# A change to a kernel

A Trainium2 kernel in Tile for eight cores. Each change is traced through the code before it is run; then its result is given, and at the end why.

## The inputs

From the reference program:

~~~python
kernel_name = 'mk_xattn_ffn_d1_seqx_r2_276421'
~~~

The reference program's inputs, by name, type and shape, before any split over the cores:

~~~text
x: bfloat16 [8, 1024, 512]
ctx_1024: bfloat16 [8, 1024, 512]
L0_xattn_Wq: bfloat16 [512, 512]
L0_xattn_bq: bfloat16 [512]
L0_xattn_Wk: bfloat16 [512, 512]
L0_xattn_bk: bfloat16 [512]
L0_xattn_Wv: bfloat16 [512, 512]
L0_xattn_bv: bfloat16 [512]
L0_xattn_Wo: bfloat16 [512, 512]
L0_xattn_bo: bfloat16 [512]
L0_ffn_expert_sel: bfloat16 [16, 512]
L0_ffn_keys: bfloat16 [16, 512, 128]
L0_ffn_values: bfloat16 [16, 128, 512]
L0_ffn_route_scale: bfloat16 [1]
~~~

## The kernel

This version passes the check below.

~~~python
import contextlib
import math
from concourse import bass, mybir
from concourse.libnrt import (PhysicalAddress, get_dma_mask_from_physical, logical_to_physical_core_id)
BF = mybir.dt.bfloat16
F32 = mybir.dt.float32
ALU = mybir.AluOpType
ACTF = mybir.ActivationFunctionType
ENG = mybir.EngineType
def input_shard_spec():
    b = ("core_a", "core_b", "hbm")
    return {"x": (b, None, None), "ctx_1024": (b, None, None)}
def kernel(tc, ins, outs):
    nc = tc.nc
    out = outs[0]
    pid = nc.sync.partition_id()
    NB, NH, HD = 8, 16, 32
    SC = 1.0 / math.sqrt(HD)
    xv = ins["x"][0].rearrange("(b p) d -> p b d", p=128)
    cv = ins["ctx_1024"][0].rearrange("(b p) d -> p b d", p=128)
    wv = {n: ins["L0_xattn_W" + n].rearrange("(c p) m -> p c m", p=128) for n in "qkvo"}
    keysv = ins["L0_ffn_keys"].rearrange("e (c p) h -> p e c h", p=128)
    valsv = ins["L0_ffn_values"].rearrange("e p d -> p e d")
    stage = [nc.dram_tensor(f"stage{c}", [7, 128, 512], BF) for c in range(NB)]
    gdr = [nc.dram_tensor(f"gdr{c}", [16, 256], BF) for c in range(4)]
    with contextlib.ExitStack() as es:
        cst = es.enter_context(tc.sbuf_pool(name="cst", bufs=1))
        wk = es.enter_context(tc.sbuf_pool(name="wk", bufs=2))
        fes = es.enter_context(contextlib.ExitStack())
        pool = {"p": fes.enter_context(tc.psum_pool(name="pf", bufs=1)), "n": 6}
        def k4(shape, name):
            return wk.tile(shape, BF, name=name, tag="k4", bufs=10)
        XT = cst.tile([128, NB, 512], BF, name="XT")
        xt = [XT[:, i, :] for i in range(NB)]
        xb = [cst.tile([128, 512], F32, name=f"xb{i}") for i in range(NB)]
        ctx = [k4([128, 4, 512], f"ctx{i}") for i in range(2)]
        W = {n: k4([128, 4, 512], f"W{n}") for n in "kqv"}
        W["o"] = cst.tile([128, 4, 512], BF, name="Wo")
        keys = cst.tile([128, 16, 4, 128], BF, name="keys")
        vals = cst.tile([128, 16, 512], BF, name="vals")
        brow = cst.tile([8, 128], BF, name="brow")
        bo_bc = cst.tile([128, 512], BF, name="bo_bc")
        bv_bc = cst.tile([128, 512], BF, name="bv_bc")
        rs_bf = cst.tile([128, 1], BF, name="rs_bf")
        sel = cst.tile([16, 512], BF, name="sel")
        es.enter_context(tc.manual_schedule(engines={ENG.PE, ENG.Activation, ENG.DVE, ENG.Pool, ENG.SP}))
        for q in range(2):
            nc.sync.dma_start(out=ctx[0][:, 2 * q:2 * q + 2], in_=cv[:, 2 * q:2 * q + 2, :])
        nc.scalar.dma_start(out=W["k"][:], in_=wv["k"])
        nc.sync.dma_start(out=XT[:, 0:4], in_=xv[:, 0:4, :])
        nc.scalar.dma_start(out=W["q"][:], in_=wv["q"])
        ident = cst.tile([128, 128], BF, name="ident")
        nc.gpsimd.memset(ident[:], 1.0)
        nc.gpsimd.affine_select(out=ident[:], in_=ident[:], pattern=[[-1, 128]], compare_op=ALU.is_equal, fill=0.0, base=0, channel_multiplier=1)
        nhalf = cst.tile([128, 1], F32, name="nhalf")
        nc.gpsimd.memset(nhalf[:], -0.5)
        for k, n in enumerate("qk"):
            nc.gpsimd.dma_start(out=brow[4 * k:4 * k + 4, :], in_=ins["L0_xattn_b" + n].rearrange("(c p) -> c p", p=128))
        nc.sync.dma_start(out=ctx[1][:], in_=cv[:, 4:8, :])
        nc.sync.dma_start(out=XT[:, 4:8], in_=xv[:, 4:8, :])
        nc.sync.dma_start(out=W["v"][:], in_=wv["v"])
        nc.gpsimd.dma_start(out=bv_bc[:], in_=ins["L0_xattn_bv"][:].partition_broadcast(128))
        nc.gpsimd.dma_start(out=sel[:], in_=ins["L0_ffn_expert_sel"][:, :])
        nc.gpsimd.dma_start(out=bo_bc[:], in_=ins["L0_xattn_bo"][:].partition_broadcast(128))
        nc.gpsimd.dma_start(out=rs_bf[:], in_=ins["L0_ffn_route_scale"][:].partition_broadcast(128))
        nc.sync.dma_start(out=W["o"][:], in_=wv["o"])
        for q in range(2):
            nc.sync.dma_start(out=keys[:, 8 * q:8 * q + 8], in_=keysv[:, 8 * q:8 * q + 8])
        for q in range(2):
            nc.sync.dma_start(out=vals[:, 8 * q:8 * q + 8], in_=valsv[:, 8 * q:8 * q + 8])
        def fp(shape, dt=F32, name="f"):
            return pool["p"].tile(shape, dt, name=name, tag="F", bufs=pool["n"])
        def ap_(shape, dt=F32, name="a"):
            return pool["p"].tile(shape, dt, name=name, tag="A", bufs=1)
        Vt = [cst.tile([128, NH, HD + 1], BF, name=f"V{j}") for j in range(NB)]
        for j in range(NB):
            nc.gpsimd.memset(Vt[j][:, :, HD:HD + 1], 1.0)
        QT = [cst.tile([128, 1024], BF, name=f"QT{m}") for m in range(4)]
        KT = [cst.tile([128, 1024], BF, name=f"KT{m}") for m in range(4)]
        def ln_stats(src):
            st = wk.tile([128, 6], F32, name="st", bufs=4)
            nc.vector.bn_stats(out=st[:], in_=src)
            mv = wk.tile([128, 2], F32, name="mv", bufs=4)
            nc.vector.bn_aggr(out=mv[:], in_=st[:])
            rstd = wk.tile([128, 1], F32, name="rstd", bufs=4)
            nc.vector.tensor_scalar(out=rstd[:], in0=mv[:, 1:2], scalar1=1e-5, scalar2=None, op0=ALU.add)
            nc.gpsimd.tensor_tensor(out=rstd[:], in0=rstd[:], in1=nhalf[:], op=ALU.pow)
            return mv, rstd
        def ln_apply(dst, src, mv, rstd):
            nc.vector.tensor_scalar(out=dst, in0=src, scalar1=mv[:, 0:1], scalar2=rstd[:], op0=ALU.subtract, op1=ALU.mult)
        def transp4(pt, src):
            for c in range(4):
                nc.tensor.transpose(pt[:, c, :], src[:, 128 * c:128 * c + 128], ident[:])
        bT = cst.tile([128, 8], F32, name="bT")
        def unit_tr(dst, src, eng):
            pt = fp([128, 4, 128], BF, "pt")
            transp4(pt, src)
            if eng == "a":
                return lambda: nc.scalar.copy(out=dst, in_=pt[:])
            return lambda: nc.vector.tensor_copy(out=dst, in_=pt[:])
        def unit_kq(T, w, bcol, src, m, hf, eng):
            p = fp([128, 512])
            for c in range(4):
                nc.tensor.matmul(p[:], W[w][:, c, 128 * m:128 * m + 128], src[:, c, :], start=(c == 0), stop=(c == 3))
            dst = T[m][:, 512 * hf:512 * hf + 512]
            if eng == "a":
                return lambda: nc.scalar.activation(out=dst, in_=p[:], func=ACTF.Identity, bias=bT[:, bcol + m:bcol + m + 1])
            return lambda: nc.vector.tensor_scalar(out=dst, in0=p[:], scalar1=bT[:, bcol + m:bcol + m + 1], scalar2=None, op0=ALU.add)
        def unit_v(cT, j):
            b = j % 4
            p = fp([128, 512])
            for c in range(4):
                nc.tensor.matmul(p[:], cT[:, c, 128 * b:128 * b + 128], W["v"][:, c, :], start=(c == 0), stop=(c == 3))
            return lambda: nc.vector.tensor_tensor(out=Vt[j][:, :, 0:HD], in0=p[:].rearrange("p (h d) -> p h d", d=HD), in1=bv_bc[:].rearrange("p (h d) -> p h d", d=HD), op=ALU.add)
        queue = []
        pend = []
        later = []
        def flush():
            while pend:
                pend.pop(0)()
        def F(n=1):
            for _ in range(n):
                if queue:
                    ev = queue.pop(0)()
                    ls = list(later)
                    later.clear()
                    flush()
                    for f in ls:
                        f()
                    pend.append(ev) if ev is not None else None
                else:
                    flush()
        cT = [None, None]
        xT = [None, None]
        mvr = {}
        for i in range(4):
            mvr[i] = ln_stats(xt[i])
        def xn_of(i):
            xn = wk.tile([128, 512], BF, name="xn", bufs=3)
            ln_apply(xn[:], xt[i], *mvr[i])
            return xn
        cT[0] = k4([128, 4, 512], "cT")
        xT[0] = k4([128, 4, 512], "xT")
        for b in range(4):
            queue.append(lambda b=b: unit_tr(cT[0][:, :, 128 * b:128 * b + 128], ctx[0][:, b, :], "a"))
        F(4)
        pb = ap_([128, 8], BF, "pb")
        nc.tensor.transpose(pb[:], brow[:], ident[0:8, 0:8])
        flush()
        nc.vector.tensor_copy(out=bT[:], in_=pb[:])
        for m in range(4):
            queue.append(lambda m=m: unit_kq(KT, "k", 4, cT[0], m, 0, "a"))
        for b in range(4):
            queue.append(lambda b=b: unit_tr(xT[0][:, :, 128 * b:128 * b + 128], xn_of(b), "v"))
        F(8)
        flush()
        cT[1] = k4([128, 4, 512], "cT")
        xT[1] = k4([128, 4, 512], "xT")
        for m in range(4):
            queue.append(lambda m=m: unit_kq(QT, "q", 0, xT[0], m, 0, "a"))
            queue.append(lambda b=m: unit_tr(cT[1][:, :, 128 * b:128 * b + 128], ctx[1][:, b, :], "a"))
        for i in range(4, 8):
            mvr[i] = ln_stats(xt[i])
        F(8)
        for b in range(4):
            queue.append(lambda b=b: unit_tr(xT[1][:, :, 128 * b:128 * b + 128], xn_of(4 + b), "v"))
        F(4)
        flush()
        psel = ap_([128, 4, 16], BF, "psel")
        for c in range(4):
            nc.tensor.transpose(psel[:, c, :], sel[:, 128 * c:128 * c + 128], ident[0:16, 0:16])
        selT = cst.tile([128, 4, 16], BF, name="selT")
        nc.vector.tensor_copy(out=selT[:], in_=psel[:])
        rs = cst.tile([128, 1], F32, name="rs")
        nc.vector.tensor_copy(out=rs[:], in_=rs_bf[:])
        fes.close()
        ps = es.enter_context(tc.psum_pool(name="ps", bufs=1))
        pool["p"], pool["n"] = ps, 2
        def add_xb(i):
            nc.gpsimd.tensor_tensor(out=xb[i][:], in0=xt[i], in1=bo_bc[:], op=ALU.add)
        for i in range(3):
            add_xb(i)
        def qv(j):
            queue.append(lambda: unit_v(cT[j // 4], j))
        def qk2(T, w, bc, src, m):
            queue.append(lambda: unit_kq(T, w, bc, src, m, 1, "v"))
        qv(0), qv(1)
        for m in range(4):
            qk2(QT, "q", 0, xT[1], m)
        qv(2)
        for m in range(4):
            qk2(KT, "k", 4, cT[1], m)
        for j in range(3, 8):
            qv(j)
        PT = {}
        def scores(j, g):
            if not 0 <= j < NB:
                return
            lo = 128 if j == 0 else 0
            hi = 256 if j == NB - 1 else 384
            q0 = 128 * (j - 1)
            s = ps.tile([128, 4, 512], F32, name="s", tag="S", bufs=1)
            for i in range(4):
                nc.tensor.matmul(s[:, i, lo:hi], KT[g][32 * i:32 * i + 32, 128 * j:128 * j + 128],
                                 QT[g][32 * i:32 * i + 32, q0 + lo:q0 + hi], start=True, stop=True,
                                 tile_position=(32 * i, 0))
            pt = wk.tile([128, 4, 384], BF, name="PT", bufs=15)
            nc.scalar.activation(out=pt[:, :, lo:hi], in_=s[:, :, lo:hi], func=ACTF.Exp, scale=SC)
            if j > 0:
                nc.gpsimd.affine_select(out=pt[:, :, 0:128], in_=pt[:, :, 0:128], pattern=[[0, 4], [1, 128]], compare_op=ALU.is_ge, fill=0.0, base=0, channel_multiplier=-1)
            if j < NB - 1:
                nc.gpsimd.affine_select(out=pt[:, :, 256:384], in_=pt[:, :, 256:384], pattern=[[0, 4], [-1, 128]], compare_op=ALU.is_ge, fill=0.0, base=0, channel_multiplier=1)
            PT[j, g] = pt
        st = {}
        def ok(b):
            return 0 <= b < NB
        def pv(b, h2):
            js = [j for j in (b - 1, b, b + 1) if ok(j)]
            o = ps.tile([128, 8, HD + 1], F32, name="o", tag="O", bufs=1)
            for k in range(8):
                h = 8 * h2 + k
                for j in js:
                    sl = 128 * (b - j + 1)
                    nc.tensor.matmul(o[:, k, :], PT[j, h // 4][:, h % 4, sl:sl + 128], Vt[j][:, h, :], start=(j == js[0]), stop=(j == js[-1]))
            st["o"] = o
        def norm(b, h2):
            o = st["o"]
            if h2 == 0:
                st["ao"] = wk.tile([128, 512], BF, name="ao", bufs=2)
            rc = wk.tile([128, 8, 1], F32, name="rc", bufs=2)
            nc.vector.reciprocal(out=rc[:], in_=o[:, :, HD:HD + 1])
            nc.vector.tensor_tensor(out=st["ao"][:, 256 * h2:256 * h2 + 256].rearrange("p (h d) -> p h d", d=HD), in0=o[:, :, 0:HD], in1=rc[:].to_broadcast([128, 8, HD]), op=ALU.mult)
        x2T = {}
        gT = {}
        gbc = {}
        def router(b, lg):
            ls = wk.tile([128, 16], F32, name="ls", bufs=2)
            nc.vector.tensor_copy(out=ls[:], in_=lg[:])
            ex = wk.tile([128, 16], F32, name="ex", bufs=2)
            nc.scalar.activation(out=ex[:], in_=lg[:], func=ACTF.Exp, scale=-1.0)
            m8 = wk.tile([128, 8], F32, name="m8", bufs=2)
            nc.vector.max(out=m8[:], in_=ls[:])
            nc.vector.tensor_scalar(out=ex[:], in0=ex[:], scalar1=1.0, scalar2=None, op0=ALU.add)
            sg = wk.tile([128, 16], F32, name="sg", bufs=2)
            nc.vector.reciprocal(out=sg[:], in_=ex[:])
            gs = wk.tile([128, 16], F32, name="gs", bufs=2)
            sm = wk.tile([128, 1], F32, name="sm", bufs=2)
            nc.vector.scalar_tensor_tensor(out=gs[:], in0=ls[:], scalar=m8[:, 3:4], in1=sg[:], op0=ALU.is_ge, op1=ALU.mult, accum_out=sm[:])
            rr = wk.tile([128, 1], F32, name="rr", bufs=2)
            nc.vector.tensor_scalar(out=rr[:], in0=sm[:], scalar1=1e-9, scalar2=None, op0=ALU.max)
            nc.vector.reciprocal(out=rr[:], in_=rr[:])
            gb = wk.tile([128, 16], BF, name="gb", bufs=2)
            nc.vector.tensor_scalar(out=gb[:], in0=gs[:], scalar1=rr[:], scalar2=rs[:], op0=ALU.mult, op1=ALU.mult)
            return gb
        cc = es.enter_context(tc.collective(replica_groups=[list(range(8))], shared_outs=[s[:] for s in stage], sems=NB))
        def send(c):
            for arm in tc.SwitchCoreId([ENG.Pool], n=128):
                lg = arm.logical
                r = lg % 8
                dst = logical_to_physical_core_id(lg - r, arm.node_id_4, trn_type="TRN2")
                me = arm.pa.phys
                if r != 0:
                    mask = get_dma_mask_from_physical(me, dst)
                    pa = PhysicalAddress.from_phys(dst)
                    cc.remote_dma(stage[c][r - 1], xt[c], remote_sem=cc.sems[c], pid=pa.pnc, routing_id=pa.rid, dma_engine_mask=mask)
                else:
                    cc.wait_entry_barrier(synchronizes=[stage[c][:]])
                    n = sum(bin(get_dma_mask_from_physical(logical_to_physical_core_id(lg + q, arm.node_id_4, trn_type="TRN2"), me)).count("1") for q in range(1, 8))
                    cc.wait_inc(cc.sems[c], n, acquire=[stage[c][:]])
        def store(cs):
            with tc.If(pid == 0):
                for c in cs:
                    nc.sync.dma_start(out=out[0, 128 * c:128 * c + 128, :], in_=xt[c])
                    nc.sync.dma_start(out=out[1:8, 128 * c:128 * c + 128, :], in_=stage[c][:])
        stores = []
        sent = {}
        def flush_stores(s):
            ready = [c for c in stores if sent.setdefault(c, s) < s]
            if ready:
                store(ready)
                for c in ready:
                    stores.remove(c)
        def queue_ffn(c):
            hT = [None, None]
            def f1(k):
                if k % 4 == 0:
                    hT[k // 4] = k4([128, 8, 256], "hT")
                p = fp([128, 2, 256])
                for u in range(2):
                    for cc_ in range(4):
                        nc.tensor.matmul(p[:, u, :], keys[:, 2 * k + u, cc_, :], x2T[c][:, cc_, :], start=(cc_ == 0), stop=(cc_ == 3))
                kk = 2 * (k % 4)
                h = hT[k // 4]
                g = gbc[c][k // 4]
                return lambda: nc.vector.scalar_tensor_tensor(out=h[:, kk:kk + 2, :], in0=p[:], scalar=0.0, in1=g[:, kk:kk + 2, :], op0=ALU.max, op1=ALU.mult)
            hold = {}
            def f2(b, k):
                i = 2 * c + b
                if k == 0:
                    hold[b] = fp([128, 512])
                p = hold[b]
                for e in range(4 * k, 4 * k + 4):
                    nc.tensor.matmul(p[:], hT[e // 8][:, e % 8, 128 * b:128 * b + 128], vals[:, e, :], start=(e == 0), stop=(e == 15))
                if k < 3:
                    return None
                def ev():
                    nc.vector.tensor_tensor(out=xt[i], in0=p[:], in1=xb[i][:], op=ALU.add)
                    later.append(lambda: send(i))
                    stores.append(i)
                return ev
            for k in range(8):
                queue.append(lambda k=k: f1(k))
            for b in range(2):
                for k in range(4):
                    queue.append(lambda b=b, k=k: f2(b, k))
        def slot(s, nf):
            b = s - 2
            a = s - 3
            flush()
            scores(s, 0)
            if ok(b):
                pv(b, 0)
            if ok(a):
                xn = wk.tile([128, 512], BF, name="xn", bufs=3)
                ln_apply(xn[:], xb[a][:], *st.pop("ln"))
                c = a // 2
                if a % 2 == 0:
                    x2T[c] = wk.tile([128, 4, 256], BF, name="x2T", bufs=3)
                    gT[c] = wk.tile([16, 256], BF, name="gT", bufs=2)
            F(nf[0])
            if ok(b):
                norm(b, 0)
            scores(s, 1)
            if ok(b):
                pv(b, 1)
            if ok(a):
                pt = ap_([128, 4, 128], BF, "pt")
                transp4(pt, xn)
            F(nf[1])
            if ok(a):
                nc.vector.tensor_copy(out=x2T[c][:, :, 128 * (a % 2):128 * (a % 2) + 128], in_=pt[:])
            if ok(b):
                norm(b, 1)
            scores(s, 2)
            if ok(a):
                lg = ap_([128, 16], F32, "lg")
                for cc_ in range(4):
                    nc.tensor.matmul(lg[:], x2T[c][:, cc_, 128 * (a % 2):128 * (a % 2) + 128], selT[:, cc_, :], start=(cc_ == 0), stop=(cc_ == 3))
            F(nf[2])
            if ok(a):
                gb = router(a, lg)
            if ok(b):
                pt = ap_([128, 4, 128], BF, "pt")
                transp4(pt, st["ao"])
                aoT = wk.tile([128, 4, 128], BF, name="aoT", bufs=2)
                nc.scalar.copy(out=aoT[:], in_=pt[:])
            scores(s, 3)
            F(nf[3])
            if ok(a):
                pg = ap_([16, 128], BF, "pg")
                nc.tensor.transpose(pg[:], gb[:], ident[:])
                nc.vector.tensor_copy(out=gT[c][:, 128 * (a % 2):128 * (a % 2) + 128], in_=pg[:])
                if a % 2 == 1:
                    nc.sync.dma_start(out=gdr[c][:], in_=gT[c][:])
                    gbc[c] = []
                    for q in range(2):
                        t = k4([128, 8, 256], "gbc")
                        nc.sync.dma_start(out=t[:], in_=gdr[c][8 * q:8 * q + 8, :].partition_broadcast(128))
                        gbc[c].append(t)
                    queue_ffn(c)
            if ok(b):
                p = ap_([128, 512])
                for cc_ in range(4):
                    nc.tensor.matmul(p[:], aoT[:, cc_, :], W["o"][:, cc_, :], start=(cc_ == 0), stop=(cc_ == 3))
            F(nf[4])
            if ok(b):
                nc.vector.tensor_tensor(out=xb[b][:], in0=p[:], in1=xb[b][:], op=ALU.add)
                st["ln"] = ln_stats(xb[b][:])
        for s in range(NB + 3):
            if s < 3:
                slot(s, [1, 1, 1, 1, 0])
            elif s < 5:
                slot(s, [1, 1, 0, 0, 0])
            else:
                slot(s, [1, 2, 2, 2, 1])
            if s in (1, 2, 3, 4, 5):
                add_xb(s + 2)
            flush_stores(s)
        k = 0
        while queue:
            F(1)
            k += 1
            if k % 4 == 0:
                flush_stores(100 + k)
        flush()
        for f in later:
            f()
        for c in list(stores):
            store([c])
~~~

## The check

Each version is built for the chip and then run in the instruction-level simulator with its race detector on. The run must end, and the outputs must be finite and agree with the reference within bounds. A version can fail by a data race, a semaphore race, a deadlock, NaN or inf, wrong values, a read of memory that it has not written, or a refusal by the build. The simulator fills memory that was never written with NaN and refuses most reads of bytes that still belong to an earlier tile. Tile gives a tile its slot at its first write; tiles of one tag take their slots in the order in which the code first writes them, while other ready work may be reordered; a deadlock over slots is found when the kernel is built.

## Change 1, to the kernel above

~~~diff
--- before.py
+++ after.py
@@ -29,11 +29,11 @@
         fes = es.enter_context(contextlib.ExitStack())
         pool = {"p": fes.enter_context(tc.psum_pool(name="pf", bufs=1)), "n": 6}
         def k4(shape, name):
-            return wk.tile(shape, BF, name=name, tag="k4", bufs=10)
+            return wk.tile(shape, BF, name=name, tag="k4", bufs=9)
         XT = cst.tile([128, NB, 512], BF, name="XT")
         xt = [XT[:, i, :] for i in range(NB)]
         xb = [cst.tile([128, 512], F32, name=f"xb{i}") for i in range(NB)]
-        ctx = [k4([128, 4, 512], f"ctx{i}") for i in range(2)]
+        ctxt = [k4([128, 4, 512], f"ctx{i}") for i in range(2)]
         W = {n: k4([128, 4, 512], f"W{n}") for n in "kqv"}
         W["o"] = cst.tile([128, 4, 512], BF, name="Wo")
         keys = cst.tile([128, 16, 4, 128], BF, name="keys")
@@ -44,10 +44,9 @@
         rs_bf = cst.tile([128, 1], BF, name="rs_bf")
         sel = cst.tile([16, 512], BF, name="sel")
         es.enter_context(tc.manual_schedule(engines={ENG.PE, ENG.Activation, ENG.DVE, ENG.Pool, ENG.SP}))
-        for q in range(2):
-            nc.sync.dma_start(out=ctx[0][:, 2 * q:2 * q + 2], in_=cv[:, 2 * q:2 * q + 2, :])
+        nc.sync.dma_start(out=ctxt[0][:, 0:2], in_=cv[:, 0:2, :])
         nc.scalar.dma_start(out=W["k"][:], in_=wv["k"])
-        nc.sync.dma_start(out=XT[:, 0:4], in_=xv[:, 0:4, :])
+        nc.sync.dma_start(out=XT[:, 0:2], in_=xv[:, 0:2, :])
         nc.scalar.dma_start(out=W["q"][:], in_=wv["q"])
         ident = cst.tile([128, 128], BF, name="ident")
         nc.gpsimd.memset(ident[:], 1.0)
@@ -56,14 +55,16 @@
         nc.gpsimd.memset(nhalf[:], -0.5)
         for k, n in enumerate("qk"):
             nc.gpsimd.dma_start(out=brow[4 * k:4 * k + 4, :], in_=ins["L0_xattn_b" + n].rearrange("(c p) -> c p", p=128))
-        nc.sync.dma_start(out=ctx[1][:], in_=cv[:, 4:8, :])
+        nc.sync.dma_start(out=XT[:, 2:4], in_=xv[:, 2:4, :])
+        nc.sync.dma_start(out=ctxt[0][:, 2:4], in_=cv[:, 2:4, :])
+        nc.sync.dma_start(out=W["v"][:], in_=wv["v"])
         nc.sync.dma_start(out=XT[:, 4:8], in_=xv[:, 4:8, :])
-        nc.sync.dma_start(out=W["v"][:], in_=wv["v"])
         nc.gpsimd.dma_start(out=bv_bc[:], in_=ins["L0_xattn_bv"][:].partition_broadcast(128))
+        nc.gpsimd.dma_start(out=bo_bc[:], in_=ins["L0_xattn_bo"][:].partition_broadcast(128))
         nc.gpsimd.dma_start(out=sel[:], in_=ins["L0_ffn_expert_sel"][:, :])
-        nc.gpsimd.dma_start(out=bo_bc[:], in_=ins["L0_xattn_bo"][:].partition_broadcast(128))
         nc.gpsimd.dma_start(out=rs_bf[:], in_=ins["L0_ffn_route_scale"][:].partition_broadcast(128))
         nc.sync.dma_start(out=W["o"][:], in_=wv["o"])
+        nc.sync.dma_start(out=ctxt[1][:], in_=cv[:, 4:8, :])
         for q in range(2):
             nc.sync.dma_start(out=keys[:, 8 * q:8 * q + 8], in_=keysv[:, 8 * q:8 * q + 8])
         for q in range(2):
@@ -78,11 +79,11 @@
         QT = [cst.tile([128, 1024], BF, name=f"QT{m}") for m in range(4)]
         KT = [cst.tile([128, 1024], BF, name=f"KT{m}") for m in range(4)]
         def ln_stats(src):
-            st = wk.tile([128, 6], F32, name="st", bufs=4)
+            st = wk.tile([128, 6], F32, name="st", bufs=8)
             nc.vector.bn_stats(out=st[:], in_=src)
-            mv = wk.tile([128, 2], F32, name="mv", bufs=4)
+            mv = wk.tile([128, 2], F32, name="mv", bufs=8)
             nc.vector.bn_aggr(out=mv[:], in_=st[:])
-            rstd = wk.tile([128, 1], F32, name="rstd", bufs=4)
+            rstd = wk.tile([128, 1], F32, name="rstd", bufs=8)
             nc.vector.tensor_scalar(out=rstd[:], in0=mv[:, 1:2], scalar1=1e-5, scalar2=None, op0=ALU.add)
             nc.gpsimd.tensor_tensor(out=rstd[:], in0=rstd[:], in1=nhalf[:], op=ALU.pow)
             return mv, rstd
@@ -98,16 +99,23 @@
             if eng == "a":
                 return lambda: nc.scalar.copy(out=dst, in_=pt[:])
             return lambda: nc.vector.tensor_copy(out=dst, in_=pt[:])
-        def unit_kq(T, w, bcol, src, m, hf, eng):
-            p = fp([128, 512])
-            for c in range(4):
-                nc.tensor.matmul(p[:], W[w][:, c, 128 * m:128 * m + 128], src[:, c, :], start=(c == 0), stop=(c == 3))
-            dst = T[m][:, 512 * hf:512 * hf + 512]
-            if eng == "a":
-                return lambda: nc.scalar.activation(out=dst, in_=p[:], func=ACTF.Identity, bias=bT[:, bcol + m:bcol + m + 1])
-            return lambda: nc.vector.tensor_scalar(out=dst, in0=p[:], scalar1=bT[:, bcol + m:bcol + m + 1], scalar2=None, op0=ALU.add)
-        def unit_v(cT, j):
-            b = j % 4
+        def unit_kq(T, w, bcol, src, q, m2, eng):
+            p = fp([128, 2, 256])
+            for u in range(2):
+                m = 2 * m2 + u
+                for c in range(4):
+                    nc.tensor.matmul(p[:, u, :], W[w][:, c, 128 * m:128 * m + 128], src[:, c, :], start=(c == 0), stop=(c == 3))
+            def ev():
+                for u in range(2):
+                    m = 2 * m2 + u
+                    dst = T[m][:, 256 * q:256 * q + 256]
+                    if eng == "a":
+                        nc.scalar.activation(out=dst, in_=p[:, u, :], func=ACTF.Identity, bias=bT[:, bcol + m:bcol + m + 1])
+                    else:
+                        nc.vector.tensor_scalar(out=dst, in0=p[:, u, :], scalar1=bT[:, bcol + m:bcol + m + 1], scalar2=None, op0=ALU.add)
+            return ev
+        def unit_v(j):
+            cT, b = cTq[j // 2], j % 2
             p = fp([128, 512])
             for c in range(4):
                 nc.tensor.matmul(p[:], cT[:, c, 128 * b:128 * b + 128], W["v"][:, c, :], start=(c == 0), stop=(c == 3))
@@ -121,7 +129,7 @@
         def F(n=1):
             for _ in range(n):
                 if queue:
-                    ev = queue.pop(0)()
+                    ev = queue.pop(0)[0]()
                     ls = list(later)
                     later.clear()
                     flush()
@@ -130,68 +138,81 @@
                     pend.append(ev) if ev is not None else None
                 else:
                     flush()
-        cT = [None, None]
-        xT = [None, None]
+        cTq = {}
+        xTq = {}
         mvr = {}
-        for i in range(4):
-            mvr[i] = ln_stats(xt[i])
         def xn_of(i):
             xn = wk.tile([128, 512], BF, name="xn", bufs=3)
             ln_apply(xn[:], xt[i], *mvr[i])
             return xn
-        cT[0] = k4([128, 4, 512], "cT")
-        xT[0] = k4([128, 4, 512], "xT")
-        for b in range(4):
-            queue.append(lambda b=b: unit_tr(cT[0][:, :, 128 * b:128 * b + 128], ctx[0][:, b, :], "a"))
-        F(4)
+        def tr_c(i, eng):
+            if i % 2 == 0:
+                cTq[i // 2] = wk.tile([128, 4, 256], BF, name="cT", bufs=3)
+            return unit_tr(cTq[i // 2][:, :, 128 * (i % 2):128 * (i % 2) + 128], ctxt[i // 4][:, i % 4, :], eng)
+        def tr_x(i, eng):
+            if i % 2 == 0:
+                xTq[i // 2] = wk.tile([128, 4, 256], BF, name="xT", bufs=2)
+            return unit_tr(xTq[i // 2][:, :, 128 * (i % 2):128 * (i % 2) + 128], xn_of(i), eng)
+        def put(fn, dl=99):
+            queue.append((fn, dl))
+        for i in range(4):
+            mvr[i] = ln_stats(xt[i])
+        for i in range(2):
+            put(lambda i=i: tr_c(i, "a"))
+        F(2)
         pb = ap_([128, 8], BF, "pb")
         nc.tensor.transpose(pb[:], brow[:], ident[0:8, 0:8])
         flush()
         nc.vector.tensor_copy(out=bT[:], in_=pb[:])
-        for m in range(4):
-            queue.append(lambda m=m: unit_kq(KT, "k", 4, cT[0], m, 0, "a"))
-        for b in range(4):
-            queue.append(lambda b=b: unit_tr(xT[0][:, :, 128 * b:128 * b + 128], xn_of(b), "v"))
-        F(8)
-        flush()
-        cT[1] = k4([128, 4, 512], "cT")
-        xT[1] = k4([128, 4, 512], "xT")
-        for m in range(4):
-            queue.append(lambda m=m: unit_kq(QT, "q", 0, xT[0], m, 0, "a"))
-            queue.append(lambda b=m: unit_tr(cT[1][:, :, 128 * b:128 * b + 128], ctx[1][:, b, :], "a"))
-        for i in range(4, 8):
-            mvr[i] = ln_stats(xt[i])
-        F(8)
-        for b in range(4):
-            queue.append(lambda b=b: unit_tr(xT[1][:, :, 128 * b:128 * b + 128], xn_of(4 + b), "v"))
+        for m in range(2):
+            put(lambda m=m: unit_kq(KT, "k", 4, cTq[0], 0, m, "a"))
+        for i in range(2):
+            put(lambda i=i: tr_x(i, "v"))
         F(4)
         flush()
-        psel = ap_([128, 4, 16], BF, "psel")
-        for c in range(4):
-            nc.tensor.transpose(psel[:, c, :], sel[:, 128 * c:128 * c + 128], ident[0:16, 0:16])
-        selT = cst.tile([128, 4, 16], BF, name="selT")
-        nc.vector.tensor_copy(out=selT[:], in_=psel[:])
-        rs = cst.tile([128, 1], F32, name="rs")
-        nc.vector.tensor_copy(out=rs[:], in_=rs_bf[:])
+        for m in range(2):
+            put(lambda m=m: unit_kq(QT, "q", 0, xTq[0], 0, m, "v"))
+        F(2)
+        flush()
         fes.close()
         ps = es.enter_context(tc.psum_pool(name="ps", bufs=1))
         pool["p"], pool["n"] = ps, 2
+        selT = cst.tile([128, 4, 16], BF, name="selT")
+        rs = cst.tile([128, 1], F32, name="rs")
+        def unit_sel():
+            psel = fp([128, 4, 16], BF, "psel")
+            for c in range(4):
+                nc.tensor.transpose(psel[:, c, :], sel[:, 128 * c:128 * c + 128], ident[0:16, 0:16])
+            def ev():
+                nc.vector.tensor_copy(out=selT[:], in_=psel[:])
+                nc.vector.tensor_copy(out=rs[:], in_=rs_bf[:])
+            return ev
         def add_xb(i):
             nc.gpsimd.tensor_tensor(out=xb[i][:], in0=xt[i], in1=bo_bc[:], op=ALU.add)
-        for i in range(3):
-            add_xb(i)
-        def qv(j):
-            queue.append(lambda: unit_v(cT[j // 4], j))
-        def qk2(T, w, bc, src, m):
-            queue.append(lambda: unit_kq(T, w, bc, src, m, 1, "v"))
-        qv(0), qv(1)
-        for m in range(4):
-            qk2(QT, "q", 0, xT[1], m)
-        qv(2)
-        for m in range(4):
-            qk2(KT, "k", 4, cT[1], m)
-        for j in range(3, 8):
-            qv(j)
+        def put_q(q):
+            for i in (2 * q, 2 * q + 1):
+                put(lambda i=i: tr_x(i, "v"), 2 * q - 1)
+            for m in range(2):
+                put(lambda m=m: unit_kq(QT, "q", 0, xTq[q], q, m, "v"), 2 * q - 1)
+        def put_k(q):
+            for i in (2 * q, 2 * q + 1):
+                put(lambda i=i: tr_c(i, "v"), 2 * q)
+            for m in range(2):
+                put(lambda m=m: unit_kq(KT, "k", 4, cTq[q], q, m, "a"), 2 * q)
+        def put_v(j):
+            put(lambda: unit_v(j), max(2, j + 1))
+        put_q(1)
+        put_k(1)
+        put_v(0), put_v(1)
+        put_q(2)
+        put_v(2)
+        put(unit_sel, 3)
+        put_k(2)
+        put_v(3)
+        put_q(3)
+        put_v(4)
+        put_k(3)
+        put_v(5), put_v(6), put_v(7)
         PT = {}
         def scores(j, g):
             if not 0 <= j < NB:
@@ -309,56 +330,80 @@
                     stores.append(i)
                 return ev
             for k in range(8):
-                queue.append(lambda k=k: f1(k))
+                put(lambda k=k: f1(k))
             for b in range(2):
                 for k in range(4):
-                    queue.append(lambda b=b, k=k: f2(b, k))
-        def slot(s, nf):
+                    put(lambda b=b, k=k: f2(b, k))
+        def slot(s, T):
             b = s - 2
             a = s - 3
+            while queue and queue[0][1] <= s:
+                F(1)
             flush()
+            T = max(T, sum(1 for x in queue if x[1] <= s + 1))
+            done = [0, 0]
+            def FF():
+                done[0] += 1
+                n = (done[0] * T + 3) // 7 - done[1]
+                done[1] += n
+                F(n) if n else flush()
+            if s < 2:
+                for i in (2 * s + 4, 2 * s + 5):
+                    mvr[i] = ln_stats(xt[i])
             scores(s, 0)
             if ok(b):
                 pv(b, 0)
+            FF()
+            if ok(b):
+                norm(b, 0)
             if ok(a):
                 xn = wk.tile([128, 512], BF, name="xn", bufs=3)
                 ln_apply(xn[:], xb[a][:], *st.pop("ln"))
                 c = a // 2
                 if a % 2 == 0:
-                    x2T[c] = wk.tile([128, 4, 256], BF, name="x2T", bufs=3)
+                    x2T[c] = wk.tile([128, 4, 256], BF, name="x2T", bufs=2)
                     gT[c] = wk.tile([16, 256], BF, name="gT", bufs=2)
-            F(nf[0])
-            if ok(b):
-                norm(b, 0)
             scores(s, 1)
             if ok(b):
                 pv(b, 1)
+            FF()
+            if ok(b):
+                norm(b, 1)
             if ok(a):
                 pt = ap_([128, 4, 128], BF, "pt")
                 transp4(pt, xn)
-            F(nf[1])
+            FF()
             if ok(a):
                 nc.vector.tensor_copy(out=x2T[c][:, :, 128 * (a % 2):128 * (a % 2) + 128], in_=pt[:])
-            if ok(b):
-                norm(b, 1)
             scores(s, 2)
+            if ok(b):
+                pt = ap_([128, 4, 128], BF, "pt")
+                transp4(pt, st["ao"])
+            FF()
+            if ok(b):
+                aoT = wk.tile([128, 4, 128], BF, name="aoT", bufs=2)
+                nc.vector.tensor_copy(out=aoT[:], in_=pt[:])
             if ok(a):
                 lg = ap_([128, 16], F32, "lg")
                 for cc_ in range(4):
                     nc.tensor.matmul(lg[:], x2T[c][:, cc_, 128 * (a % 2):128 * (a % 2) + 128], selT[:, cc_, :], start=(cc_ == 0), stop=(cc_ == 3))
-            F(nf[2])
+            FF()
             if ok(a):
                 gb = router(a, lg)
-            if ok(b):
-                pt = ap_([128, 4, 128], BF, "pt")
-                transp4(pt, st["ao"])
-                aoT = wk.tile([128, 4, 128], BF, name="aoT", bufs=2)
-                nc.scalar.copy(out=aoT[:], in_=pt[:])
             scores(s, 3)
-            F(nf[3])
+            if ok(b):
+                p = ap_([128, 512])
+                for cc_ in range(4):
+                    nc.tensor.matmul(p[:], aoT[:, cc_, :], W["o"][:, cc_, :], start=(cc_ == 0), stop=(cc_ == 3))
+            FF()
+            if ok(b):
+                nc.vector.tensor_tensor(out=xb[b][:], in0=p[:], in1=xb[b][:], op=ALU.add)
+                st["ln"] = ln_stats(xb[b][:])
             if ok(a):
                 pg = ap_([16, 128], BF, "pg")
                 nc.tensor.transpose(pg[:], gb[:], ident[:])
+            FF()
+            if ok(a):
                 nc.vector.tensor_copy(out=gT[c][:, 128 * (a % 2):128 * (a % 2) + 128], in_=pg[:])
                 if a % 2 == 1:
                     nc.sync.dma_start(out=gdr[c][:], in_=gT[c][:])
@@ -368,23 +413,11 @@
                         nc.sync.dma_start(out=t[:], in_=gdr[c][8 * q:8 * q + 8, :].partition_broadcast(128))
                         gbc[c].append(t)
                     queue_ffn(c)
-            if ok(b):
-                p = ap_([128, 512])
-                for cc_ in range(4):
-                    nc.tensor.matmul(p[:], aoT[:, cc_, :], W["o"][:, cc_, :], start=(cc_ == 0), stop=(cc_ == 3))
-            F(nf[4])
-            if ok(b):
-                nc.vector.tensor_tensor(out=xb[b][:], in0=p[:], in1=xb[b][:], op=ALU.add)
-                st["ln"] = ln_stats(xb[b][:])
-        for s in range(NB + 3):
-            if s < 3:
-                slot(s, [1, 1, 1, 1, 0])
-            elif s < 5:
-                slot(s, [1, 1, 0, 0, 0])
-            else:
-                slot(s, [1, 2, 2, 2, 1])
-            if s in (1, 2, 3, 4, 5):
-                add_xb(s + 2)
+        add_xb(0)
+        for s, T in enumerate([4, 5, 6, 6, 6, 9, 9, 8, 8, 6, 5]):
+            slot(s, T)
+            if s < 7:
+                add_xb(s + 1)
             flush_stores(s)
         k = 0
         while queue:
~~~

### Trace

**Step 1. Hunks in order.**
- `k4` goes from 10 slots to 9, and `ctx` becomes `ctxt`.
- The first load of `XT` is split, the second load of `ctxt[0]` moves behind both halves, and `ctxt[1]` moves behind `W["o"]`. `bo_bc` moves ahead of `sel`.
- `st`, `mv` and `rstd` go from 4 to 8 slots.
- `unit_kq` now covers a 256-column quarter for two heads-groups, in one `[128, 2, 256]` bank. `unit_v(j)` reads `cTq[j // 2]`.
- The queue holds `(fn, deadline)` pairs, and `F` takes `[0]`.
- `cT` (3 slots) and `xT` (2 slots) are new 256-wide tags in `wk`.
- Only quarter 0 is made before `fes.close()`. The rest, with `unit_sel`, is queued.
- `slot` is reordered with seven `FF` calls. `x2T` goes from 3 to 2. `aoT` is copied on VectorE. `add_xb` is spread over the slots.

**Step 2. Names and loads.** Does any printed use of the old `ctx`, `cT` or `xT` lists remain? The uses were in the removed loads and allocations and in the removed `unit_tr`, `unit_kq` and `unit_v` calls; `tr_c` reads `ctxt[i // 4][:, i % 4, :]`, and `queue_ffn` uses `put`. `XT` blocks 0:2, 2:4 and 4:8 cover 0 to 7. `ctxt[0]` gets 0:2 and 2:4; `ctxt[1]` gets all four blocks. Every byte read has a writer traced earlier.

**Step 3. `unit_kq` shapes and the bank.** `p` is 2·256·4 = 2048 bytes, one bank. The moving operand `src[:, c, :]` is [128, 256] and `dst = T[m][:, 256 * q:256 * q + 256]` matches. Does the second group's `start` spoil the first? The Trainium skill's PSUM page says `first_mm` clears bits over the bank and not data. Group u=0 has finished its four matmuls before u=1 starts, so nothing further accumulates there, and the sums survive. The bias column `bcol + m` lies in 0..3 for q and 4..7 for k, as `brow` is laid out. `bT` is written before the first K unit is put.

**Step 4. Deadlines against readers.** Queue order gives deadlines q1: 1; k1, v0, v1: 2; q2, v2, sel: 3; k2, v3: 4; q3, v4: 5; k3, v5: 6; v6: 7; v7: 8. They never decrease, so testing only `queue[0][1] <= s` suffices, and the `flush()` after it emits the last evacuation.
- `scores(0)` reads Q columns 0..255 and K block 0, which is quarter 0, made before the loop.
- `scores(1)` reads Q 0..383, so q1, deadline 1.
- `scores(2)` reads K 256..383, so k1, deadline 2.
- `scores(3)` reads Q 256..639, so q2, deadline 3; `scores(4)` needs k2, deadline 4.
- `scores(5)` reads Q up to 895, so q3, deadline 5; `scores(6)` needs k3, deadline 6.
- `pv(b)` runs in slot b+2 and reads `Vt[b+1]`, deadline max(2, b+2). The last, `Vt[7]`, is first read by `pv(6)` in slot 8.
- `selT` is first read by `lg` in slot 3, and `unit_sel` has deadline 3.

No operand is read before its writer is traced.

**Step 5. Unit counts.** `FF` runs seven times and (7T+3)//7 = T, so each slot issues exactly T. With 33 projection units: slot 0 issues 4; slot 1 issues max(5, 6) = 6; slots 2, 3 and 4 issue 6 each, total 28; slot 5 issues the last 5 and then 4 FFN units. Slots 6 to 10 issue 9, 8, 8, 6 and 5 FFN units, cumulative 13, 21, 29, 35, 40. FFN batches arrive at the ends of slots 4, 6, 8 and 10, so 16, 32, 48 and 64 are available. The queue never empties inside the loop, and 24 units remain for the tail.

**Step 6. Slot deadlocks: does a first write need a slot whose last reader is traced later?**
- `k4`, 9 slots: five loads, `gbc` and `hT` of c=0 make nine. `gbc` of c=1 (end of slot 6) reuses load tiles; the last projections ran in slot 5. Its `hT` and c=2's first `gbc` take the other loads. c=2 and c=3 then reuse c=0's tiles, finished by unit 15 in slot 7, and after those c=1's `gbc` and first `hT`, finished by unit 31 in slot 9, before c=3's tiles.
- `x2T`, 2 slots: `x2T[2]` is first written in slot 7. `x2T[0]`'s last reader is FFN unit 7, in slot 6. `x2T[3]` is written in slot 9; `x2T[1]`'s last reader is unit 23, in slot 8.
- `cT`, 3 slots: `cTq[3]` comes after v1, the last reader of `cTq[0]`. `xT`: each quarter's Q units precede the next quarter.
- `xn`, 3 slots: the slot's own `xn` is written, one `FF` passes, then `transp4` reads it. In slots 3 and 4 that `FF` issues (12+3)//7 − (6+3)//7 = 1 unit, so at most one other `xn` intervenes.
- `mv` and `rstd`, 8: `ln_stats` of 0..3, then 4, 5 in slot 0 and 6, 7 in slot 1. The ninth, in slot 2, replaces `mvr[0]`, read before the loop; `mvr[6]` is read in slot 3, before its slot is reused.
- `PT`, 15: tile (s,3) needs (s−3,0), whose last reader `pv(s-2, 0)` precedes it in slot s; (s,0) needs (s−4,1), read in slot s−1.

None of these waits points forward.

**Step 7. PSUM tags.** After `fes.close()`, preceded by `flush()`: S 4 banks, O 1, A 1, F 2, total 8. On A the sequence is `pt` of `xn`, its copy, `pt` of `ao`, the `aoT` copy, `lg`, `router`, `p`, the `xb` add, `pg`, the `gT` copy. Each reader is traced before the next writer, and rebinding `pt` comes after its copy. On O, `norm(b, 0)` precedes `pv(b, 1)`. On F, `hold[b]` keeps one bank while the pending `f1(7)` is flushed during the next unit; the second hold takes that freed bank. All closes.

**Step 8. Values in `slot`.** Is `st["ao"]` complete at its transpose? `norm(b, 1)` now precedes `transp4(pt, st["ao"])`. `st["ln"]` is set late in slot s and popped in slot s+1 for a = b. `xb[b]` is needed in slot b+2; `add_xb(b)` ends slot b−1. The write of `xt[i]` by the FFN comes after all readers of the input.

**Step 9. Send before store.** Unit 11 (slot 6) returns the first `ev`; unit 12 flushes it, so `sent[0] = 6`. Slot 7's first `F` runs `send(0)`, and `flush_stores(7)` stores afterwards. In the tail four `F` calls separate checks. The leftover `later` runs before the final `store`. `wait_inc(..., acquire=[stage[c][:]])` is therefore traced ahead of each stage read. The blocks inside `cc` are unchanged; the Trainium skill does not say more about them.

**Step 10. Space and operands.** Growth is `cT` 6 KiB and `xT` 4 KiB, less 4 for `k4` and 2 for `x2T`, plus under 1 KiB. `cst` is about 88.5 KiB and `wk` about 105 KiB, near 194 in all. The Trainium skill's SBUF page gives about 208 KiB usable, a margin well over 5 KiB. The VectorE copy of `aoT` reads bf16 from PSUM and writes SBUF, which the PSUM page allows.

**Step 11. Weighing.** No fault was found. The riskiest accesses are the late Q and K quarters read by `scores`; `while queue and queue[0][1] <= s:` with the following `flush()` closes them. The next risk is the shrunken `x2T` and `k4`, closed by the unit counts. The forecast is a pass, with residual doubt in collective code not altered here.

Verdict before the run: it passes the check (chance of passing: 88 in 100).

### Result

The version read memory that it had not written, or went out of bounds.

~~~text
concourse.bass_interp.WorkerFailure: Worker process crashed during simulation: 1 (exit code 1), 2 (exit code 1), 3 (exit code 1), 4 (exit code 1), 5 (exit code 1), 6 (exit code 1), 7 (exit code 1), 8 (exit code 1)
Worker 1 raised RuntimeError: Attempt to read data for sbuf tensor cT_403 (id: 85) accessed memory that's partially uninitialized
(The other workers' errors are in this exception's `raised`, and on stderr.)
~~~

## Trying a fix

The message names `cT_403`, a partly unwritten cT tile. `F` calls the next unit before `flush()` emits the previous evacuation. In slot 1, T is max(5, 6) = 6 and the cumulative unit counts over `FF` are 1, 2, 3, 3, 4, 5, 6. The first three calls therefore issue `tr_c(2)`, `tr_c(3)` and the K unit. That unit's matmuls read all 256 columns of `cTq[1]` while the copy of columns 128..255 is still in `pend`. `put_k`, with both transposes directly ahead of `unit_kq`, set this off. `put_q` has the same slip: slot 2 issues `tr_x(4)`, `tr_x(5)` and the Q unit likewise. Slot 0 escapes because its zero-unit calls flush. The pending copy must precede the matmuls; a `flush()` inside `unit_kq` serves both kinds in every slot.

~~~diff
--- before.py
+++ after.py
@@ -101,4 +101,5 @@
             return lambda: nc.vector.tensor_copy(out=dst, in_=pt[:])
         def unit_kq(T, w, bcol, src, q, m2, eng):
+            flush()
             p = fp([128, 2, 256])
             for u in range(2):
~~~

Every Q or K unit now traces the pending transpose copy before its own matmuls, so both halves of its source are written. `unit_v` follows K units of its quarter and needs nothing more. The call adds no tile and no space; it only frees an F bank earlier. All such units come before the FFN units, so send order is unchanged. The remaining doubt is a fault in the later slots or collectives that this read hid. Chance of passing: 88 in 100.

The patched version passed the check.

The pass confirms that tracing the pending transpose copy ahead of the Q and K matmuls is enough under the check; the patched version was not run on a chip. It cures the fault and keeps the change. Given up is the delayed tracing of evacuations before every `unit_kq`, the second unit of a pair included, which needs no such flush. Reordering `put_q` and `put_k` was another place to mend. No run tested slots 2 to 4 alone.

## Why change 1 failed

A unit must not read what the unit directly before it evacuates, unless a `flush()` is traced between the two. The rule comes from `F`: `ev = queue.pop(0)[0]()` traces the new unit first, and only then does `flush()` trace the older evacuation. Tile takes dependencies in traced order, so the late copy waits behind the matmuls that needed it.

Before the change, explicit `flush()` calls or other units stood between each transpose and its consumer.

A chip would be harmed: K columns would be computed from stale SBUF bytes.

The trace in hindsight. Step 4 went wrong: "No operand is read before its writer is traced." It compared deadlines with the readers in `scores`, `pv` and `lg`, and never set the reader inside the queue, `unit_kq` on `cTq[q]` or `xTq[q]`, against the one-unit delay in `F`. Step 11 then leaned on the `flush()` at the slot's head, which does nothing between two units of one slot.

Step 5 had (7T+3)//7 but used only the total. Taken call by call it shows which units are traced with no empty `FF` between them. Besides `put_q(2)`, the units of `put_k(2)` in slot 3 and `put_q(3)` in slot 4 had the same slip by the code; no run reached them before the patch. The patched version covers them too.

To carry over. When a software queue delays each unit's evacuation by one unit, check every adjacent producer and consumer in queue order, call by call within a slot, and not only the deadlines against readers outside the queue.
